# A change to a kernel

A Trainium2 kernel in raw Bass. Each change is traced through the code before it is run; then its result is given, and at the end why.

## The inputs

From the reference program:

~~~python
kernel_name = 'mk_dlrm_tower_d1_rec_r8_8ceab6'
~~~

The reference program's inputs, by name, type and shape:

~~~text
dense_ctx: float32 [512, 16]
ids: int32 [512, 27]
tbl_0: float32 [1250, 128]
tbl_1: float32 [1250, 128]
tbl_2: float32 [1000, 128]
tbl_3: float32 [1000, 128]
tbl_4: float32 [125000, 128]
tbl_5: float32 [12500, 128]
tbl_6: float32 [1000, 128]
tbl_7: float32 [1000, 128]
tbl_8: float32 [1250, 128]
tbl_9: float32 [12500, 128]
tbl_10: float32 [1000, 128]
tbl_11: float32 [1000, 128]
tbl_12: float32 [12500, 128]
tbl_13: float32 [1250, 128]
tbl_14: float32 [12500, 128]
tbl_15: float32 [1000, 128]
tbl_16: float32 [12500, 128]
tbl_17: float32 [12500, 128]
tbl_18: float32 [1000, 128]
tbl_19: float32 [1250, 128]
tbl_20: float32 [1250, 128]
tbl_21: float32 [1000, 128]
tbl_22: float32 [12500, 128]
tbl_23: float32 [1250, 128]
tbl_24: float32 [12500, 128]
tbl_25: float32 [1000, 128]
tbl_26: float32 [1250, 128]
W_top1: float32 [367, 512]
b_top1: float32 [512]
W_top2: float32 [512, 256]
b_top2: float32 [256]
W_top3: float32 [256, 1]
~~~

## The kernel

This version passes the check below.

~~~python
import numpy as np
TABLE_ROWS = [1250, 1250, 1000, 1000, 125000, 12500, 1000, 1000, 1250, 12500, 1000, 1000, 12500, 1250,
              12500, 1000, 12500, 12500, 1000, 1250, 1250, 1000, 12500, 1250, 12500, 1000, 1250]
FEATURES = len(TABLE_ROWS)
BATCH, EMBED, DENSE, HID1, HID2 = 512, 128, 16, 512, 256
PICKED_ROWS = 1000
PICKED = [f for f, rows in enumerate(TABLE_ROWS) if rows == PICKED_ROWS][:7]
FETCHED = [f for f in range(FEATURES) if f not in PICKED]
SLOTS = FETCHED + PICKED
PICKS = len(PICKED)
QUAD = 32
GROUP = 32
GROUPS = BATCH // GROUP
PER_FETCH = 128 // GROUP
FETCHES = len(FETCHED) // PER_FETCH
TILE = 128
TILES = BATCH // TILE
GROUPS_PER_TILE = TILE // GROUP
SET = 4
SETS = GROUP // SET
BLOCK = 9
BLOCKS = FEATURES // BLOCK
PLACES = 2 * BLOCK - 1
QUAD_PLACES = [(0, 5), (5, 8), (8, 13), (13, PLACES)]
STEPS = max(b - a for a, b in QUAD_PLACES)
FREE_QUADS = [c for c, (a, b) in enumerate(QUAD_PLACES) if b - a < STEPS]
DENSE_QUAD, DENSE_STEP = 3, STEPS - 1
WARM_UPS = 11
ORDER = """p0 p1 p2 t0 p3 t1 p4 t2 p5 t3 p6 t4 t5
           d0 d1 t6 d2 d3 t7 d4 u0 v0 t8 d5 x0 d6 y0 t9 d7 d8 t10 d9 u1 v1 t11 d10 x1 d11 y1
           t12 d12 u2 t13 d13 v2 t14 d14 x2 y2 t15 d15 u3 v3 x3 y3""".split()
TURNS_AMONG_PICKS = 6
PICK_K = 125
PICK_CHUNKS = PICKED_ROWS // PICK_K
CHUNKS1, CHUNKS2 = HID1 // 128, HID2 // 128
RAW_RING = 6
TABLE_RING = 3
def build(nc, table, fetch_ids, pick_ids, pick_tables, dense, w1, b1, w2, b2, w3, y):
    import concourse.bass as bass
    from concourse import mybir
    from contextlib import ExitStack
    F32, F32R, I32 = mybir.dt.float32, mybir.dt.float32r, mybir.dt.int32
    ALU, ACT = mybir.AluOpType, mybir.ActivationFunctionType
    ctx = ExitStack()
    with ctx:
        def sb(name, shape, dt=F32):
            return ctx.enter_context(nc.sbuf_tensor(name, shape, dt))
        def pb(name, shape):
            return ctx.enter_context(nc.psum_tensor(name, shape, F32))
        def sem(name):
            return ctx.enter_context(nc.semaphore(name))
        ids_sb = sb("ids_sb", [128, 2 * GROUPS * FETCHES + PICK_CHUNKS], I32)
        rows_sb = sb("rows_sb", [128, GROUPS * FETCHES], I32)
        raw = sb("raw", [128, RAW_RING, FETCHES, EMBED])
        pick_ids_sb = sb("pick_ids_sb", [128, PICKS, BATCH], I32)
        pick_rows_sb = sb("pick_rows_sb", [128, PICK_CHUNKS])
        tab = sb("tab", [128, TABLE_RING, PICK_CHUNKS * EMBED])
        tab_hi = sb("tab_hi", [128, TABLE_RING, PICK_CHUNKS * EMBED], F32R)
        tab_lo = sb("tab_lo", [128, TABLE_RING, PICK_CHUNKS * EMBED], F32R)
        onehot = sb("onehot", [128, PICK_CHUNKS, BATCH], F32R)
        emb = sb("emb", [128, BATCH, QUAD])
        dots = sb("dots", [128, STEPS, BATCH])
        w1_sb = sb("w1_sb", [128, STEPS, HID1])
        w2_sb = sb("w2_sb", [128, CHUNKS1, HID2])
        w3_sb = sb("w3_sb", [128, CHUNKS2])
        b1_sb = sb("b1_sb", [128, CHUNKS1])
        b2_sb = sb("b2_sb", [128, CHUNKS2])
        ident = sb("ident", [128, 128])
        h1 = sb("h1", [128, CHUNKS1, TILE])
        h2 = sb("h2", [128, CHUNKS2, TILE])
        y_sb = sb("y_sb", [1, BATCH])
        turn_ps = pb("turn_ps", [128, 2, 512])
        dots_ps = pb("dots_ps", [128, 4, 512])
        acc_ps = pb("acc_ps", [128, 2, 512])
        ids_in = sem("ids_in")
        rows_ready = sem("rows_ready")
        ident_ready = sem("ident_ready")
        raw_in = [sem(f"raw_in{r}") for r in range(RAW_RING)]
        pick_rows_ready = sem("pick_rows_ready")
        pick_ids_in = [sem(f"pick_ids_in{n}") for n in range(PICKS)]
        tab_in = [sem(f"tab_in{r}") for r in range(TABLE_RING)]
        hi_ready = sem("hi_ready")
        lo_ready = sem("lo_ready")
        onehot_ready = sem("onehot_ready")
        onehot_used = sem("onehot_used")
        pick_out = sem("pick_out")
        turned_a = sem("turned_a")
        turned_b = sem("turned_b")
        turn_out_a = sem("turn_out_a")
        turn_out_b = sem("turn_out_b")
        pad_zero = sem("pad_zero")
        free_zero = sem("free_zero")
        dense_in = sem("dense_in")
        w1_in = sem("w1_in")
        w23_in = sem("w23_in")
        dotted = sem("dotted")
        dots_out_act = sem("dots_out_act")
        dots_out_dve = sem("dots_out_dve")
        layer1_a = sem("layer1_a")
        layer1_b = sem("layer1_b")
        h1_a = sem("h1_a")
        h1_b = sem("h1_b")
        layer2_a = sem("layer2_a")
        layer2_b = sem("layer2_b")
        h2_a = sem("h2_a")
        h2_b = sem("h2_b")
        layer3_done = sem("layer3_done")
        y_ready = sem("y_ready")
        y_written = sem("y_written")
        FIRST_FETCHES = 3
        DOTS_OUTS = 2 * BLOCKS
        kinds = {"p": "pick", "t": "turn", "d": "dots", "u": "layer1_first", "v": "layer1_second", "x": "layer2", "y": "layer3"}
        order = [(kinds[x[0]], int(x[1:])) for x in ORDER]
        COLS = SET * FEATURES
        def turn_out(engine_copy, g, bank):
            a, b = (0, FIRST_FETCHES) if bank == 0 else (FIRST_FETCHES, FETCHES)
            src = turn_ps[:, bank, 0:(b - a) * 128].rearrange("p (f s) -> p f s", s=GROUP)
            dst = emb[:, g * GROUP:(g + 1) * GROUP, PER_FETCH * a:PER_FETCH * b].rearrange("p s f -> p f s")
            return engine_copy(dst, src)
        def dots_out(engine, engine_copy, g, samples, out):
            half = 2 * (g % 2)
            for turn, block in enumerate(reversed(range(BLOCKS))):
                rows = QUAD if block == BLOCKS - 1 else BLOCK * (block + 1)
                for at, s in enumerate(samples):
                    if turn >= 1:
                        engine.wait_ge(out, DOTS_OUTS * g + 2 * (turn - 1) + at + 1)
                    for c, (k0, k1) in enumerate(QUAD_PLACES):
                        j = FEATURES * s + (BLOCK * block + 1 + k0) % FEATURES
                        src = dots_ps[QUAD * s:QUAD * s + rows, half:half + 2, 0:4 * COLS].rearrange(
                            "p b (q x) -> p b q x", q=4)[:, :, :, j:j + k1 - k0]
                        dst = dots[QUAD * c:QUAD * c + rows, 0:k1 - k0, g * GROUP:(g + 1) * GROUP].rearrange(
                            "p t (b q s) -> p b q t s", b=2, q=4)[:, :, :, :, s]
                        last = engine_copy(dst, src)
                    last.then_inc(out, 1)
        def load_table(queue, n):
            rows = pick_tables[n].rearrange("(p c) d -> p (c d)", c=PICK_CHUNKS)
            queue.dma_start(tab[0:120, n % TABLE_RING, :], rows[0:120, :]).then_inc(tab_in[n % TABLE_RING], 16)
            queue.dma_start(tab[120:PICK_K, n % TABLE_RING, :], rows[120:PICK_K, :]).then_inc(tab_in[n % TABLE_RING], 16)
        block = ctx.enter_context(nc.Block())
        @block.sync
        def _(sp):
            sp.dma_start(ids_sb[:, :], fetch_ids).then_inc(ids_in, 16)
            for n in range(PICKS):
                sp.dma_start(pick_ids_sb[:, n, :], pick_ids[n:n + 1, :].broadcast_to([128, BATCH])).then_inc(pick_ids_in[n], 16)
                if n >= TABLE_RING:
                    sp.wait_ge(lo_ready, n - TABLE_RING + 1)
                    sp.wait_ge(hi_ready, n - TABLE_RING + 1)
                load_table(sp, n)
                if n == 2:
                    sp.dma_start(w1_sb[:, :, :], w1).then_inc(w1_in, 16)
            sp.dma_start(w2_sb[:, :, :], w2.rearrange("(c p) n -> p c n", p=128)).then_inc(w23_in, 16)
            sp.dma_start(w3_sb[:, :], w3).then_inc(w23_in, 16)
            sp.dma_start(b1_sb[:, :], b1).then_inc(w23_in, 16)
            sp.dma_start(b2_sb[:, :], b2).then_inc(w23_in, 16)
            sp.wait_ge(free_zero, len(FREE_QUADS))
            sp.dma_start(dots[DENSE_QUAD * QUAD:DENSE_QUAD * QUAD + DENSE, DENSE_STEP, :], dense).then_inc(dense_in, 16)
            sp.wait_ge(y_ready, TILES)
            sp.dma_start(y, y_sb[:, :]).then_inc(y_written, 16)
            sp.wait_ge(y_written, 16)
        @block.gpsimd
        def _(pool):
            nc.gpsimd.memset(ident[:, :], 0.0).then_inc(ident_ready, 1)
            pool.wait_ge(ident_ready, 1)
            nc.gpsimd.affine_select(out=ident[:, :], in_=ident[:, :], compare_op=ALU.not_equal, fill=1.0, base=0,
                                    pattern=[[-1, 128]], channel_multiplier=1).then_inc(ident_ready, 1)
            pool.wait_ge(ident_ready, 2)
            for i, c in enumerate(FREE_QUADS):
                if i >= 1:
                    pool.wait_ge(free_zero, i)
                k0, k1 = QUAD_PLACES[c]
                nc.gpsimd.memset(dots[QUAD * c:QUAD * (c + 1), k1 - k0:STEPS, :], 0.0).then_inc(free_zero, 1)
            pool.wait_ge(rows_ready, 1)
            for g in range(GROUPS):
                if g >= RAW_RING:
                    pool.wait_ge(turned_b, g - RAW_RING + 1)
                for k in range(FETCHES):
                    at = g * FETCHES + k
                    pool.indirect_dma_start(raw[:, g % RAW_RING, k, :], None, table,
                                            bass.IndirectOffsetOnAxis(rows_sb[:, at:at + 1], 0)).then_inc(
                                                raw_in[g % RAW_RING], 16)
        @block.vector
        def _(dve):
            nc.vector.memset(emb[:, :, FEATURES:QUAD], 0.0).then_inc(pad_zero, 1)
            dve.wait_ge(ids_in, 16)
            fetched = GROUPS * FETCHES
            nc.vector.tensor_tensor(rows_sb[:, :], ids_sb[:, 0:fetched], ids_sb[:, fetched:2 * fetched], ALU.add).then_inc(rows_ready, 1)
            nc.vector.tensor_copy(pick_rows_sb[:, :], ids_sb[:, 2 * fetched:2 * fetched + PICK_CHUNKS]).then_inc(pick_rows_ready, 1)
            dve.wait_ge(pick_rows_ready, 1)
            for kind, n in order:
                if kind == "pick":
                    dve.wait_ge(pick_ids_in[n], 16)
                    for c in range(PICK_CHUNKS):
                        if n >= 1:
                            dve.wait_ge(onehot_used, (n - 1) * PICK_CHUNKS + c + 1)
                        nc.vector.tensor_scalar(onehot[0:PICK_K, c, :], pick_ids_sb[0:PICK_K, n, :],
                                                pick_rows_sb[0:PICK_K, c:c + 1], None, ALU.is_equal).then_inc(onehot_ready, 1)
                        if c == (PICK_CHUNKS - 1 if n == 0 else 0):
                            dve.wait_ge(hi_ready, n + 1)
                            dve.wait_ge(tab_in[n % TABLE_RING], 32 * (n // TABLE_RING + 1))
                            if n >= TABLE_RING:
                                dve.wait_ge(onehot_used, PICK_CHUNKS * (n - TABLE_RING + 1))
                            nc.vector.tensor_tensor(tab_lo[0:PICK_K, n % TABLE_RING, :], tab[0:PICK_K, n % TABLE_RING, :],
                                                    tab_hi[0:PICK_K, n % TABLE_RING, :].bitcast(F32), ALU.subtract).then_inc(lo_ready, 1)
                elif kind == "turn" and n >= TURNS_AMONG_PICKS:
                    dve.wait_ge(turned_b, n + 1)
                    turn_out(nc.vector.tensor_copy, n, 1).then_inc(turn_out_b, 1)
                elif kind == "dots":
                    dve.wait_ge(dotted, n + 1)
                    dots_out(dve, nc.vector.tensor_copy, n, (2, 3), dots_out_dve)
                elif kind == "layer1_second":
                    if n == 0:
                        dve.wait_ge(w23_in, 64)
                    if n >= 1:
                        dve.wait_ge(layer2_b, n)
                    dve.wait_ge(layer1_b, n + 1)
                    for m in (2, 3):
                        last = nc.vector.tensor_scalar(h1[:, m, :], acc_ps[:, 1, 128 * (m - 2):128 * (m - 1)],
                                                       b1_sb[:, m:m + 1], 0.0, ALU.add, ALU.max)
                    last.then_inc(h1_b, 1)
                elif kind == "layer2":
                    if n >= 1:
                        dve.wait_ge(layer3_done, n)
                    dve.wait_ge(layer2_b, n + 1)
                    nc.vector.tensor_scalar(h2[:, 1, :], acc_ps[:, 1, 0:TILE], b2_sb[:, 1:2], 0.0, ALU.add, ALU.max).then_inc(h2_b, 1)
        @block.scalar
        def _(act):
            def high_half(n):
                act.wait_ge(tab_in[n % TABLE_RING], 32 * (n // TABLE_RING + 1))
                if n >= TABLE_RING:
                    act.wait_ge(onehot_used, PICK_CHUNKS * (n - TABLE_RING + 1))
                nc.scalar.copy(tab_hi[0:PICK_K, n % TABLE_RING, :], tab[0:PICK_K, n % TABLE_RING, :]).then_inc(hi_ready, 1)
            def pick_out_of_psum(n):
                act.wait_ge(onehot_used, PICK_CHUNKS * (n + 1))
                nc.scalar.copy(emb[:, :, len(FETCHED) + n], acc_ps[:, n % 2, :]).then_inc(pick_out, 1)
            for i, (kind, n) in enumerate(order):
                if i >= 1 and order[i - 1] == ("pick", PICKS - 1):
                    pick_out_of_psum(PICKS - 1)
                if kind == "pick":
                    if n == 0:
                        high_half(0)
                    if n + 1 < PICKS:
                        high_half(n + 1)
                    if n >= 1:
                        pick_out_of_psum(n - 1)
                elif kind == "turn":
                    act.wait_ge(turned_a, n + 1)
                    turn_out(nc.scalar.copy, n, 0).then_inc(turn_out_a, 1)
                    if n < TURNS_AMONG_PICKS:
                        act.wait_ge(turned_b, n + 1)
                        turn_out(nc.scalar.copy, n, 1).then_inc(turn_out_b, 1)
                elif kind == "dots":
                    act.wait_ge(dotted, n + 1)
                    dots_out(act, nc.scalar.copy, n, (0, 1), dots_out_act)
                elif kind == "layer1_first":
                    if n == 0:
                        act.wait_ge(w23_in, 64)
                    if n >= 1:
                        act.wait_ge(layer2_b, n)
                    act.wait_ge(layer1_a, n + 1)
                    for m in (0, 1):
                        last = nc.scalar.activation(h1[:, m, :], acc_ps[:, 0, 128 * m:128 * (m + 1)], ACT.Relu,
                                                    bias=b1_sb[:, m:m + 1])
                    last.then_inc(h1_a, 1)
                elif kind == "layer2":
                    if n >= 1:
                        act.wait_ge(layer3_done, n)
                    act.wait_ge(layer2_a, n + 1)
                    nc.scalar.activation(h2[:, 0, :], acc_ps[:, 0, 0:TILE], ACT.Relu, bias=b2_sb[:, 0:1]).then_inc(h2_a, 1)
                elif kind == "layer3":
                    act.wait_ge(layer3_done, n + 1)
                    nc.scalar.copy(y_sb[:, n * TILE:(n + 1) * TILE], acc_ps[0:1, 0, 0:TILE]).then_inc(y_ready, 1)
        @block.tensor
        def _(pe):
            def layer1(n, half):
                for m in (2 * half, 2 * half + 1):
                    for t in range(STEPS):
                        last = nc.tensor.matmul(acc_ps[:, half, 128 * (m % 2):128 * (m % 2 + 1)],
                                                w1_sb[:, t, 128 * m:128 * (m + 1)], dots[:, t, n * TILE:(n + 1) * TILE],
                                                start=t == 0, stop=t == STEPS - 1)
                return last
            pe.wait_ge(ident_ready, 2)
            for _ in range(WARM_UPS):
                nc.tensor.matmul(turn_ps[:, 1, 0:128], ident[:, :], ident[:, :], start=True, stop=True)
            for kind, n in order:
                if kind == "pick":
                    pe.wait_ge(hi_ready, n + 1)
                    if n >= 1:
                        pe.wait_ge(lo_ready, n + 1)
                    if n >= 2:
                        pe.wait_ge(pick_out, n - 1)
                    passes = [[(tab_hi, c)] for c in range(PICK_CHUNKS)] + [[(tab_lo, c)] for c in range(PICK_CHUNKS)]
                    if n >= 1:
                        passes = [[(tab_hi, c), (tab_lo, c)] for c in range(PICK_CHUNKS)]
                    for products in passes:
                        for part, c in products:
                            if part is tab_hi:
                                pe.wait_ge(onehot_ready, n * PICK_CHUNKS + c + 1)
                            elif n == 0 and c == 0:
                                pe.wait_ge(lo_ready, 1)
                            last = nc.tensor.matmul(acc_ps[:, n % 2, :], part[0:PICK_K, n % TABLE_RING, EMBED * c:EMBED * (c + 1)],
                                                    onehot[0:PICK_K, c, :], start=part is tab_hi and c == 0,
                                                    stop=part is tab_lo and c == PICK_CHUNKS - 1)
                        if part is tab_lo:
                            last.then_inc(onehot_used, 1)
                elif kind == "turn":
                    pe.wait_ge(raw_in[n % RAW_RING], 16 * FETCHES * (n // RAW_RING + 1))
                    if n >= 1:
                        pe.wait_ge(turn_out_a, n)
                    for k in range(FETCHES):
                        if k == FIRST_FETCHES and n >= 1:
                            pe.wait_ge(turn_out_b, n)
                        bank, at = (0, k) if k < FIRST_FETCHES else (1, k - FIRST_FETCHES)
                        last = nc.tensor.transpose(turn_ps[:, bank, 128 * at:128 * (at + 1)], raw[:, n % RAW_RING, k, :], ident[:, :])
                        if k == FIRST_FETCHES - 1:
                            last.then_inc(turned_a, 1)
                    last.then_inc(turned_b, 1)
                elif kind == "dots":
                    if n == 0:
                        pe.wait_ge(pad_zero, 1)
                        pe.wait_ge(pick_out, PICKS)
                    pe.wait_ge(turn_out_a, n + 1)
                    pe.wait_ge(turn_out_b, n + 1)
                    if n >= 2:
                        pe.wait_ge(dots_out_act, DOTS_OUTS * (n - 1))
                        pe.wait_ge(dots_out_dve, DOTS_OUTS * (n - 1))
                    for q in range(SETS):
                        at = n * GROUP + SET * q
                        bank = 2 * (n % 2) + q // 4
                        last = nc.tensor.matmul(dots_ps[:, bank, COLS * (q % 4):COLS * (q % 4 + 1)],
                                                emb[:, at:at + SET, :].rearrange("p s f -> p (s f)"),
                                                emb[:, at:at + SET, 0:FEATURES], start=True, stop=True)
                    last.then_inc(dotted, 1)
                elif kind == "layer1_first":
                    done = DOTS_OUTS * GROUPS_PER_TILE * (n + 1)
                    pe.wait_ge(dots_out_act, done)
                    pe.wait_ge(dots_out_dve, done)
                    if n == 0:
                        pe.wait_ge(w1_in, 16)
                        pe.wait_ge(dense_in, 16)
                    if n >= 1:
                        pe.wait_ge(y_ready, n)
                        pe.wait_ge(h2_b, n)
                    layer1(n, 0).then_inc(layer1_a, 1)
                elif kind == "layer1_second":
                    layer1(n, 1).then_inc(layer1_b, 1)
                elif kind == "layer2":
                    pe.wait_ge(h1_a, n + 1)
                    if n == 0:
                        pe.wait_ge(w23_in, 64)
                    for m in range(CHUNKS2):
                        for k in range(CHUNKS1):
                            if m == 0 and k == 2:
                                pe.wait_ge(h1_b, n + 1)
                            last = nc.tensor.matmul(acc_ps[:, m, 0:TILE], w2_sb[:, k, 128 * m:128 * (m + 1)],
                                                    h1[:, k, :], start=k == 0, stop=k == CHUNKS1 - 1)
                        last.then_inc((layer2_a, layer2_b)[m], 1)
                else:
                    for k in range(CHUNKS2):
                        pe.wait_ge((h2_a, h2_b)[k], n + 1)
                        last = nc.tensor.matmul(acc_ps[0:1, 0, 0:TILE], w3_sb[:, k:k + 1], h2[:, k, :],
                                                start=k == 0, stop=k == CHUNKS2 - 1)
                    last.then_inc(layer3_done, 1)
def kernel(**inputs):
    import concourse.bacc as bacc
    from concourse import mybir
    from concourse.bass_utils import run_bass_kernel_spmd
    tables = [np.ascontiguousarray(inputs[f"tbl_{f}"]) for f in range(FEATURES)]
    ids = np.ascontiguousarray(inputs["ids"])
    fetch_ids = ids[:, FETCHED].reshape(GROUPS, GROUP, FETCHES, PER_FETCH).transpose(3, 1, 0, 2).reshape(128, -1)
    starts = np.concatenate([[0], np.cumsum([TABLE_ROWS[f] for f in FETCHED])[:-1]]).astype(np.int32)
    base = np.broadcast_to(starts.reshape(1, 1, FETCHES, PER_FETCH), (GROUPS, GROUP, FETCHES, PER_FETCH))
    pick_rows = np.arange(128 * PICK_CHUNKS, dtype=np.int32).reshape(128, PICK_CHUNKS)
    W1 = np.ascontiguousarray(inputs["W_top1"])
    w1 = np.zeros((4, QUAD, STEPS, HID1), W1.dtype)
    for i in range(FEATURES):
        for c, (k0, k1) in enumerate(QUAD_PLACES):
            for k in range(k0, k1):
                j = (i // BLOCK * BLOCK + 1 + k) % FEATURES
                if j // BLOCK != i // BLOCK or j > i:
                    lo, hi = sorted((SLOTS[i], SLOTS[j]))
                    w1[c, i, k - k0] = W1[hi * (hi - 1) // 2 + lo]
    w1[DENSE_QUAD, 0:DENSE, DENSE_STEP] = W1[FEATURES * (FEATURES - 1) // 2:]
    arrays = {
        "table": np.concatenate([tables[f] for f in FETCHED]),
        "fetch_ids": np.concatenate([fetch_ids, base.transpose(3, 1, 0, 2).reshape(128, -1), pick_rows], axis=1),
        "pick_ids": ids[:, PICKED].T,
        **{f"pick_table{n}": tables[f] for n, f in enumerate(PICKED)},
        "dense": inputs["dense_ctx"].T,
        "w1": w1.reshape(128, STEPS, HID1),
        "b1": inputs["b_top1"].reshape(CHUNKS1, 128).T,
        "w2": inputs["W_top2"],
        "b2": inputs["b_top2"].reshape(CHUNKS2, 128).T,
        "w3": inputs["W_top3"].reshape(CHUNKS2, 128).T,
    }
    arrays = {k: np.ascontiguousarray(a) for k, a in arrays.items()}
    nc = bacc.Bacc("TRN2", target_bir_lowering=False, num_devices=1)
    ap = {k: nc.dram_tensor(f"in_{k}", a.shape, mybir.dt.from_np(a.dtype), kind="ExternalInput").ap() for k, a in arrays.items()}
    y = nc.dram_tensor("out_y", (1, BATCH), mybir.dt.float32, kind="ExternalOutput").ap()
    build(nc, ap["table"], ap["fetch_ids"], ap["pick_ids"], [ap[f"pick_table{n}"] for n in range(PICKS)],
          ap["dense"], ap["w1"], ap["b1"], ap["w2"], ap["b2"], ap["w3"], y)
    r = run_bass_kernel_spmd(nc, [{f"in_{k}": a for k, a in arrays.items()}], core_ids=[0])
    return r.results[0]["out_y"].reshape(BATCH, 1)
~~~

## The check

Each version is built for the chip and then run in the instruction-level simulator with its race detector on. The run must end, and the outputs must be finite and agree with the reference within bounds. A version can fail by a data race, a semaphore race, a deadlock, NaN or inf, wrong values, a read of memory that it has not written, or a refusal by the build. The simulator fills memory that was never written with NaN and refuses most reads of bytes that still belong to an earlier tile.

## Change 1, to the kernel above

~~~diff
--- before.py
+++ after.py
@@ -27,8 +27,8 @@
 DENSE_QUAD, DENSE_STEP = 3, STEPS - 1
 WARM_UPS = 11
 ORDER = """p0 p1 p2 t0 p3 t1 p4 t2 p5 t3 p6 t4 t5
-           d0 d1 t6 d2 d3 t7 d4 u0 v0 t8 d5 x0 d6 y0 t9 d7 d8 t10 d9 u1 v1 t11 d10 x1 d11 y1
-           t12 d12 u2 t13 d13 v2 t14 d14 x2 y2 t15 d15 u3 v3 x3 y3""".split()
+           d0 d1 d2 t6 d3 d4 t7 u0 v0 d5 t8 d6 x0 t9 d7 t10 y0 d8 u1 d9 t11 v1 d10 t12 x1 d11 y1
+           d12 t13 u2 v2 t14 d13 x2 t15 d14 d15 y2 z3""".split()
 TURNS_AMONG_PICKS = 6
 PICK_K = 125
 PICK_CHUNKS = PICKED_ROWS // PICK_K
@@ -66,6 +66,7 @@
         b1_sb = sb("b1_sb", [128, CHUNKS1])
         b2_sb = sb("b2_sb", [128, CHUNKS2])
         ident = sb("ident", [128, 128])
+        zero = sb("zero", [128, 1, 1])
         h1 = sb("h1", [128, CHUNKS1, TILE])
         h2 = sb("h2", [128, CHUNKS2, TILE])
         y_sb = sb("y_sb", [1, BATCH])
@@ -74,6 +75,7 @@
         acc_ps = pb("acc_ps", [128, 2, 512])
         ids_in = sem("ids_in")
         rows_ready = sem("rows_ready")
+        zero_ready = sem("zero_ready")
         ident_ready = sem("ident_ready")
         raw_in = [sem(f"raw_in{r}") for r in range(RAW_RING)]
         pick_rows_ready = sem("pick_rows_ready")
@@ -108,23 +110,30 @@
         y_ready = sem("y_ready")
         y_written = sem("y_written")
         FIRST_FETCHES = 3
-        DOTS_OUTS = 2 * BLOCKS
-        kinds = {"p": "pick", "t": "turn", "d": "dots", "u": "layer1_first", "v": "layer1_second", "x": "layer2", "y": "layer3"}
+        ACT_PARTS = [(0, (0, 1, 2, 3)), (1, (0, 1, 2, 3)), (2, (0,))]
+        DVE_PARTS = [(2, (1, 2, 3)), (3, (0, 1, 2, 3))]
+        ACT_OUTS, DVE_OUTS = BLOCKS * len(ACT_PARTS), BLOCKS * len(DVE_PARTS)
+        kinds = {"p": "pick", "t": "turn", "d": "dots", "u": "layer1_first", "v": "layer1_second",
+                 "x": "layer2", "y": "layer3",
+                 "z": "last_tile"}
         order = [(kinds[x[0]], int(x[1:])) for x in ORDER]
         COLS = SET * FEATURES
+        def last_h1_ps(m):
+            return (acc_ps, turn_ps)[m // 2][:, m % 2, 0:TILE]
         def turn_out(engine_copy, g, bank):
             a, b = (0, FIRST_FETCHES) if bank == 0 else (FIRST_FETCHES, FETCHES)
             src = turn_ps[:, bank, 0:(b - a) * 128].rearrange("p (f s) -> p f s", s=GROUP)
             dst = emb[:, g * GROUP:(g + 1) * GROUP, PER_FETCH * a:PER_FETCH * b].rearrange("p s f -> p f s")
             return engine_copy(dst, src)
-        def dots_out(engine, engine_copy, g, samples, out):
+        def dots_out(engine, engine_copy, g, parts, out):
             half = 2 * (g % 2)
             for turn, block in enumerate(reversed(range(BLOCKS))):
                 rows = QUAD if block == BLOCKS - 1 else BLOCK * (block + 1)
-                for at, s in enumerate(samples):
+                for at, (s, quads) in enumerate(parts):
                     if turn >= 1:
-                        engine.wait_ge(out, DOTS_OUTS * g + 2 * (turn - 1) + at + 1)
-                    for c, (k0, k1) in enumerate(QUAD_PLACES):
+                        engine.wait_ge(out, (BLOCKS * g + turn - 1) * len(parts) + at + 1)
+                    for c in quads:
+                        k0, k1 = QUAD_PLACES[c]
                         j = FEATURES * s + (BLOCK * block + 1 + k0) % FEATURES
                         src = dots_ps[QUAD * s:QUAD * s + rows, half:half + 2, 0:4 * COLS].rearrange(
                             "p b (q x) -> p b q x", q=4)[:, :, :, j:j + k1 - k0]
@@ -159,6 +168,8 @@
             sp.wait_ge(y_written, 16)
         @block.gpsimd
         def _(pool):
+            nc.gpsimd.memset(zero[:, :, :], 0.0).then_inc(zero_ready, 1)
+            pool.wait_ge(zero_ready, 1)
             nc.gpsimd.memset(ident[:, :], 0.0).then_inc(ident_ready, 1)
             pool.wait_ge(ident_ready, 1)
             nc.gpsimd.affine_select(out=ident[:, :], in_=ident[:, :], compare_op=ALU.not_equal, fill=1.0, base=0,
@@ -180,7 +191,8 @@
                                                 raw_in[g % RAW_RING], 16)
         @block.vector
         def _(dve):
-            nc.vector.memset(emb[:, :, FEATURES:QUAD], 0.0).then_inc(pad_zero, 1)
+            def dve_relu(dst, src, bias):
+                return nc.vector.tensor_scalar(dst, src, bias, 0.0, ALU.add, ALU.max)
             dve.wait_ge(ids_in, 16)
             fetched = GROUPS * FETCHES
             nc.vector.tensor_tensor(rows_sb[:, :], ids_sb[:, 0:fetched], ids_sb[:, fetched:2 * fetched], ALU.add).then_inc(rows_ready, 1)
@@ -206,7 +218,7 @@
                     turn_out(nc.vector.tensor_copy, n, 1).then_inc(turn_out_b, 1)
                 elif kind == "dots":
                     dve.wait_ge(dotted, n + 1)
-                    dots_out(dve, nc.vector.tensor_copy, n, (2, 3), dots_out_dve)
+                    dots_out(dve, nc.vector.tensor_copy, n, DVE_PARTS, dots_out_dve)
                 elif kind == "layer1_second":
                     if n == 0:
                         dve.wait_ge(w23_in, 64)
@@ -214,16 +226,28 @@
                         dve.wait_ge(layer2_b, n)
                     dve.wait_ge(layer1_b, n + 1)
                     for m in (2, 3):
-                        last = nc.vector.tensor_scalar(h1[:, m, :], acc_ps[:, 1, 128 * (m - 2):128 * (m - 1)],
-                                                       b1_sb[:, m:m + 1], 0.0, ALU.add, ALU.max)
+                        last = dve_relu(h1[:, m, :], acc_ps[:, 1, 128 * (m - 2):128 * (m - 1)], b1_sb[:, m:m + 1])
                     last.then_inc(h1_b, 1)
                 elif kind == "layer2":
                     if n >= 1:
                         dve.wait_ge(layer3_done, n)
                     dve.wait_ge(layer2_b, n + 1)
-                    nc.vector.tensor_scalar(h2[:, 1, :], acc_ps[:, 1, 0:TILE], b2_sb[:, 1:2], 0.0, ALU.add, ALU.max).then_inc(h2_b, 1)
+                    dve_relu(h2[:, 1, :], acc_ps[:, 1, 0:TILE], b2_sb[:, 1:2]).then_inc(h2_b, 1)
+                elif kind == "last_tile":
+                    dve.wait_ge(layer2_b, n)
+                    for i, m in enumerate((1, 3)):
+                        dve.wait_ge(layer1_b, n + 1 + i)
+                        dve_relu(h1[:, m, :], last_h1_ps(m), b1_sb[:, m:m + 1]).then_inc(h1_b, 1)
+                    dve.wait_ge(layer3_done, n)
+                    dve.wait_ge(layer2_b, n + 1)
+                    dve_relu(h2[:, 1, :], dots_ps[:, 1, 0:TILE], b2_sb[:, 1:2]).then_inc(h2_b, 1)
         @block.scalar
         def _(act):
+            def act_relu(dst, src, bias):
+                return nc.scalar.activation(dst, src, ACT.Relu, bias=bias)
+            def y_out_of_psum(n):
+                act.wait_ge(layer3_done, n + 1)
+                nc.scalar.copy(y_sb[:, n * TILE:(n + 1) * TILE], acc_ps[0:1, 0, 0:TILE]).then_inc(y_ready, 1)
             def high_half(n):
                 act.wait_ge(tab_in[n % TABLE_RING], 32 * (n // TABLE_RING + 1))
                 if n >= TABLE_RING:
@@ -232,6 +256,8 @@
             def pick_out_of_psum(n):
                 act.wait_ge(onehot_used, PICK_CHUNKS * (n + 1))
                 nc.scalar.copy(emb[:, :, len(FETCHED) + n], acc_ps[:, n % 2, :]).then_inc(pick_out, 1)
+            act.wait_ge(zero_ready, 1)
+            nc.scalar.copy(emb[:, :, FEATURES:QUAD], zero.broadcast_to([128, BATCH, QUAD - FEATURES])).then_inc(pad_zero, 1)
             for i, (kind, n) in enumerate(order):
                 if i >= 1 and order[i - 1] == ("pick", PICKS - 1):
                     pick_out_of_psum(PICKS - 1)
@@ -250,7 +276,7 @@
                         turn_out(nc.scalar.copy, n, 1).then_inc(turn_out_b, 1)
                 elif kind == "dots":
                     act.wait_ge(dotted, n + 1)
-                    dots_out(act, nc.scalar.copy, n, (0, 1), dots_out_act)
+                    dots_out(act, nc.scalar.copy, n, ACT_PARTS, dots_out_act)
                 elif kind == "layer1_first":
                     if n == 0:
                         act.wait_ge(w23_in, 64)
@@ -258,26 +284,44 @@
                         act.wait_ge(layer2_b, n)
                     act.wait_ge(layer1_a, n + 1)
                     for m in (0, 1):
-                        last = nc.scalar.activation(h1[:, m, :], acc_ps[:, 0, 128 * m:128 * (m + 1)], ACT.Relu,
-                                                    bias=b1_sb[:, m:m + 1])
+                        last = act_relu(h1[:, m, :], acc_ps[:, 0, 128 * m:128 * (m + 1)], b1_sb[:, m:m + 1])
                     last.then_inc(h1_a, 1)
                 elif kind == "layer2":
                     if n >= 1:
                         act.wait_ge(layer3_done, n)
                     act.wait_ge(layer2_a, n + 1)
-                    nc.scalar.activation(h2[:, 0, :], acc_ps[:, 0, 0:TILE], ACT.Relu, bias=b2_sb[:, 0:1]).then_inc(h2_a, 1)
+                    act_relu(h2[:, 0, :], acc_ps[:, 0, 0:TILE], b2_sb[:, 0:1]).then_inc(h2_a, 1)
                 elif kind == "layer3":
-                    act.wait_ge(layer3_done, n + 1)
-                    nc.scalar.copy(y_sb[:, n * TILE:(n + 1) * TILE], acc_ps[0:1, 0, 0:TILE]).then_inc(y_ready, 1)
+                    y_out_of_psum(n)
+                elif kind == "last_tile":
+                    act.wait_ge(layer2_b, n)
+                    for i, m in enumerate((0, 2)):
+                        act.wait_ge(layer1_a, n + 1 + i)
+                        act_relu(h1[:, m, :], last_h1_ps(m), b1_sb[:, m:m + 1]).then_inc(h1_a, 1)
+                    act.wait_ge(layer3_done, n)
+                    act.wait_ge(layer2_a, n + 1)
+                    act_relu(h2[:, 0, :], dots_ps[:, 0, 0:TILE], b2_sb[:, 0:1]).then_inc(h2_a, 1)
+                    y_out_of_psum(n)
         @block.tensor
         def _(pe):
-            def layer1(n, half):
-                for m in (2 * half, 2 * half + 1):
-                    for t in range(STEPS):
-                        last = nc.tensor.matmul(acc_ps[:, half, 128 * (m % 2):128 * (m % 2 + 1)],
-                                                w1_sb[:, t, 128 * m:128 * (m + 1)], dots[:, t, n * TILE:(n + 1) * TILE],
-                                                start=t == 0, stop=t == STEPS - 1)
+            def layer1(n, m, out):
+                for t in range(STEPS):
+                    last = nc.tensor.matmul(out, w1_sb[:, t, 128 * m:128 * (m + 1)], dots[:, t, n * TILE:(n + 1) * TILE],
+                                            start=t == 0, stop=t == STEPS - 1)
                 return last
+            def layer2(k, m, out):
+                return nc.tensor.matmul(out, w2_sb[:, k, 128 * m:128 * (m + 1)], h1[:, k, :], start=k == 0, stop=k == CHUNKS1 - 1)
+            def layer3(n):
+                for k in range(CHUNKS2):
+                    pe.wait_ge((h2_a, h2_b)[k], n + 1)
+                    last = nc.tensor.matmul(acc_ps[0:1, 0, 0:TILE], w3_sb[:, k:k + 1], h2[:, k, :], start=k == 0, stop=k == CHUNKS2 - 1)
+                last.then_inc(layer3_done, 1)
+            def tile_dots_out(n):
+                pe.wait_ge(dots_out_act, ACT_OUTS * GROUPS_PER_TILE * (n + 1))
+                pe.wait_ge(dots_out_dve, DVE_OUTS * GROUPS_PER_TILE * (n + 1))
+                if n >= 1:
+                    pe.wait_ge(y_ready, n)
+                    pe.wait_ge(h2_b, n)
             pe.wait_ge(ident_ready, 2)
             for _ in range(WARM_UPS):
                 nc.tensor.matmul(turn_ps[:, 1, 0:128], ident[:, :], ident[:, :], start=True, stop=True)
@@ -321,8 +365,8 @@
                     pe.wait_ge(turn_out_a, n + 1)
                     pe.wait_ge(turn_out_b, n + 1)
                     if n >= 2:
-                        pe.wait_ge(dots_out_act, DOTS_OUTS * (n - 1))
-                        pe.wait_ge(dots_out_dve, DOTS_OUTS * (n - 1))
+                        pe.wait_ge(dots_out_act, ACT_OUTS * (n - 1))
+                        pe.wait_ge(dots_out_dve, DVE_OUTS * (n - 1))
                     for q in range(SETS):
                         at = n * GROUP + SET * q
                         bank = 2 * (n % 2) + q // 4
@@ -331,18 +375,17 @@
                                                 emb[:, at:at + SET, 0:FEATURES], start=True, stop=True)
                     last.then_inc(dotted, 1)
                 elif kind == "layer1_first":
-                    done = DOTS_OUTS * GROUPS_PER_TILE * (n + 1)
-                    pe.wait_ge(dots_out_act, done)
-                    pe.wait_ge(dots_out_dve, done)
+                    tile_dots_out(n)
                     if n == 0:
                         pe.wait_ge(w1_in, 16)
                         pe.wait_ge(dense_in, 16)
-                    if n >= 1:
-                        pe.wait_ge(y_ready, n)
-                        pe.wait_ge(h2_b, n)
-                    layer1(n, 0).then_inc(layer1_a, 1)
+                    for m in (0, 1):
+                        last = layer1(n, m, acc_ps[:, 0, 128 * m:128 * (m + 1)])
+                    last.then_inc(layer1_a, 1)
                 elif kind == "layer1_second":
-                    layer1(n, 1).then_inc(layer1_b, 1)
+                    for m in (2, 3):
+                        last = layer1(n, m, acc_ps[:, 1, 128 * (m - 2):128 * (m - 1)])
+                    last.then_inc(layer1_b, 1)
                 elif kind == "layer2":
                     pe.wait_ge(h1_a, n + 1)
                     if n == 0:
@@ -351,15 +394,21 @@
                         for k in range(CHUNKS1):
                             if m == 0 and k == 2:
                                 pe.wait_ge(h1_b, n + 1)
-                            last = nc.tensor.matmul(acc_ps[:, m, 0:TILE], w2_sb[:, k, 128 * m:128 * (m + 1)],
-                                                    h1[:, k, :], start=k == 0, stop=k == CHUNKS1 - 1)
+                            last = layer2(k, m, acc_ps[:, m, 0:TILE])
                         last.then_inc((layer2_a, layer2_b)[m], 1)
+                elif kind == "layer3":
+                    layer3(n)
                 else:
-                    for k in range(CHUNKS2):
-                        pe.wait_ge((h2_a, h2_b)[k], n + 1)
-                        last = nc.tensor.matmul(acc_ps[0:1, 0, 0:TILE], w3_sb[:, k:k + 1], h2[:, k, :],
-                                                start=k == 0, stop=k == CHUNKS2 - 1)
-                    last.then_inc(layer3_done, 1)
+                    tile_dots_out(n)
+                    for m in range(CHUNKS1):
+                        layer1(n, m, last_h1_ps(m)).then_inc((layer1_a, layer1_b)[m % 2], 1)
+                    for k in range(CHUNKS1):
+                        pe.wait_ge((h1_a, h1_b)[k % 2], n + 1 + k // 2)
+                        for m in range(CHUNKS2):
+                            last = layer2(k, m, dots_ps[:, m, 0:TILE])
+                            if k == CHUNKS1 - 1:
+                                last.then_inc((layer2_a, layer2_b)[m], 1)
+                    layer3(n)
 def kernel(**inputs):
     import concourse.bacc as bacc
     from concourse import mybir
~~~

### Trace

1. The diff in order.
- `ORDER` is rewritten; tile 3's `u3 v3 x3 y3` become `z3`.
- New SBUF tensor `zero` [128,1,1] and semaphore `zero_ready`.
- `DOTS_OUTS` is replaced by `ACT_PARTS`/`DVE_PARTS` and counts `ACT_OUTS`, `DVE_OUTS`; `dots_out` takes (sample, quads) pairs; reads `dots_ps`, writes `dots`.
- `last_h1_ps` maps m=0..3 to acc banks 0, 1 and turn banks 0, 1.
- Pool memsets `zero`; the DVE memset of `emb[:, :, 27:32]` becomes an ACT copy that raises `pad_zero`.
- DVE, ACT and PE get `last_tile` branches touching `h1`, `h2`, acc, turn and dots PSUM.
- PE's layer helpers are refactored and the dots waits use the new counts.

2. Order. Does any item precede something it needs? d0 to d5 follow t0 to t5; d6 follows t6, d8 follows t8, d11 follows t11, d13 follows t13, d15 follows t15. u0 follows d3, u1 follows d7 and y0, u2 follows d11 and y1, z3 follows d15 and y2. x1 waits `layer3_done >= 1` from y0, and x2 waits for 2 from y1. The PE, ACT and DVE lists use the same sequence, and every cross-engine wait names an earlier item or an earlier stage of the same item. No cycle appears.

3. `dots_out` counts. ACT_OUTS = 3*3 = 9 and DVE_OUTS = 3*2 = 6. In group 0, ACT's turn 0 increments to 1, 2, 3. Turn 1, part 0 waits `(0+1-1)*3+0+1` = 1, and part 2 waits 3. Turn 2, part 0 waits 4. Group 15, turn 2, part 2 waits (45+1)*3+3 = 141, the increment of turn 1, part 2. The final total is 144. DVE's last wait is (45+1)*2+2 = 94, with a total of 96. Each overwrite of smaller row ranges therefore waits for the same part in the preceding turn, and the ScalarE and VectorE queues are FIFO.

4. PE reuse of `dots_ps`. d2 waits ACT 9 and DVE 6, which is all of group 0. d15 waits 9*14 = 126 and 84, which is all of groups 0 to 13, including 13 in the same half. Tile 0 waits 36 and 24; tile 3 waits 144 and 96. Both constants agree with the emitted counts.

5. Sample 2 is split. ACT copies quad place 0 to `dots` partitions 0-31; DVE copies places 1 to 3 to partitions 32-63, 64-95 and 96-127. Do the writes overlap? The quads differ, so they do not. Every (s, c) pair of the 16 appears once: ACT 4+4+1, DVE 3+4. No value is left unwritten.

6. The reads in that split deserve care. Both engines read `dots_ps[QUAD * s:QUAD * s + rows, half:half + 2, ...]` with s=2, that is PSUM partitions 64 and up in the same two banks. Formerly ACT stayed on partitions 0-63 and DVE on 64-127. Does anything order ACT's third part against DVE's first? Both wait only on `dotted` and on their own `out`, so nothing does. The Trainium skill's PSUM page states that ScalarE and VectorE reads of the same bank and quadrant in the same cycle collide on silicon. The reads may overlap: ACT reaches s=2 after eight copies, about when DVE starts its second turn on s=2. As a memory race, two reads change no bytes, and both follow the PE write through `dotted` and precede the next PE write through step 4. Whether the simulator treats concurrent reads as a bank conflict is not shown. This stays an open risk.

7. Padding. Who writes `zero` first? Pool: `memset(zero...).then_inc(zero_ready, 1)`; ACT waits `zero_ready >= 1` before copying. The source is `zero.broadcast_to([128, BATCH, QUAD - FEATURES])`, a step-0 read with shape [128,512,5], matching `emb[:, :, 27:32]`. Partitions stay in dim 0, and ACT reads and writes SBUF legally. The call is made on the tensor itself where other lines slice first; the printed lines do not show the method, and nothing marks it illegal. PE's first read of those columns is d0, behind `pe.wait_ge(pad_zero, 1)`. Other `emb` writes stop at column 26. Removing the DVE memset removes no wait; DVE's next instruction reads only `ids_sb`.

8. z3 on PE, layer 1. `tile_dots_out(3)` waits 144, 96, `y_ready >= 3` and `h2_b >= 3`. The write to acc bank 0 follows ACT's copy of y2; bank 1 follows DVE's read for h2 of tile 2. Are the turn banks free? t15's outputs were awaited at d15: `turn_out_a >= 16` and `turn_out_b >= 16`, and PE runs d15 before z3. `layer1_a` goes to 4 (m=0) and 5 (m=2), `layer1_b` to 4 (m=1) and 5 (m=3). Each m owns a bank, so ACT reading acc 0 does not share a bank with PE writing acc 1 or the turn banks.

9. z3 on ACT and DVE. Both wait `layer2_b >= 3` before overwriting `h1`; x2's final matmul raises it, and matmuls complete in program order, so all reads of `h1` are done. ACT now writes chunk 2, formerly DVE's: PE had waited `h1_b >= 3` before x2's reads, so the write-after-write is ordered transitively. Chunk 1 on DVE is ordered through `h1_a >= 3`. ACT takes m=0 at 4 and m=2 at 5; DVE takes m=1 and m=3 likewise.

10. Layer 2 of z3. k=0 waits `h1_a >= 4`, k=1 `h1_b >= 4`, k=2 `h1_a >= 5`, k=3 `h1_b >= 5`. These counts match the increments. Outputs go to dots banks 0 and 1. d14's data there are fully read under the 144/96 waits. The two accumulation groups interleave, but in different banks, so `start` at k=0 of one does not clear the other's bits. `layer2_a` and `layer2_b` reach 4. ACT reads bank 0 after its last matmul while PE writes only bank 1.

11. Layer 3 of z3. ACT and DVE wait `layer3_done >= 3` before rewriting `h2`, raised by y2. PE waits `h2_a >= 4` before its k=0 matmul and `h2_b >= 4` before its k=1 matmul, both into acc bank 0, whose h1 reader finished under `h1_a >= 4`. ACT copies after `layer3_done >= 4`, making `y_ready` 4, which sync awaits as `TILES`. No output column stays unwritten.

12. Earlier tiles under the new order. Between u0 and x0 only d5, t8 and d6 intervene, none touching acc. u1 and v1 are split by d9 and t11; v1's bank 1 is covered by u1's `h2_b >= 1`. x1 overwrites bank 0 after `h1_a >= 2`. `turn_out_b` still passes from ACT (t5, value 6) to DVE (t6), since PE awaits 6 before raising `turned_b` to 7. The raw ring keeps its `turned_b` waits.

13. Every count, buffer reuse and value path closes. The riskiest new access is the shared read of sample 2's bank and quadrant in step 6: as byte accesses it closes by `dotted` before and the 9/6 waits after, while as a bank conflict it stays possible. The second, smaller risk is `zero.broadcast_to`. The forecast is a pass, with a bank-conflict report as the main alternative.

Verdict before the run: it passes the check (chance of passing: 60 in 100).

### Result

The version failed with a data race.

~~~text
PsumBankConflict: PSUM bank conflict (core 0): Activation READ(dots_ps) and the earlier DVE READ(dots_ps) both use PSUM bank 2, partitions 64-95, and nothing orders them: the earlier instruction is DVE instruction #68 and engine Activation is only synchronized with DVE instructions through #65.
Prior Instruction I-501 : DVE TensorCopy out=[dt.float32@dots_set+245762:[[2560, 32], [4, 8], [512, 4]]] in=[dt.float32@dots_ps_set+131131:[[2048, 32], [512, 2], [108, 4], [1, 4]]]  update:S[dots_out_dve]++1
Current Instruction I-1031 : ACT TensorCopy out=[dt.float32@dots_set+2:[[2560, 32], [4, 8], [512, 5]]] in=[dt.float32@dots_ps_set+131145:[[2048, 32], [512, 2], [108, 4], [1, 5]]]  update:S[dots_out_act]++1
~~~

## Trying a fix

Step 6 found this: I-501 on DVE, `dots_ps` bank 2, partitions 64-95, is its sample 2 read; I-1031 on Activation is the read added by `(2, (0,))`. DVE #68 lies beyond #65. The repair must order both engines' sample 2 reads in every block turn.

~~~diff
--- before.py
+++ after.py
@@ -133,4 +133,8 @@
                     if turn >= 1:
                         engine.wait_ge(out, (BLOCKS * g + turn - 1) * len(parts) + at + 1)
+                    if s == 2 and out is dots_out_act:
+                        engine.wait_ge(dots_out_dve, DVE_OUTS * g + len(DVE_PARTS) * turn + 1)
+                    if s == 2 and out is dots_out_dve and turn >= 1:
+                        engine.wait_ge(dots_out_act, ACT_OUTS * g + len(ACT_PARTS) * turn)
                     for c in quads:
                         k0, k1 = QUAD_PLACES[c]
~~~

ACT reads sample 2 only after DVE's `6*g + 2*turn + 1`, and DVE's next turn waits for ACT's `9*g + 3*turn`, so the reads alternate; reuse two groups later is covered by PE. The waits form a chain without a cycle, and the 9 to 7 split of the copies stays. The remaining risk is a fault later in the run, in `last_tile`, that this one hid. Chance of passing: 88 in 100.

The patched version passed the check.

The run confirms that the added waits close the conflict and that `last_tile` hid no second fault; the patched version was not run on a chip. The try's "`dots_ps` bank 2" is not exact: the message numbers the banks of PSUM, and its offset 131131 is 64 * 2048 + 59, which lies at index 0 of `dots_ps`, so both reads belong to an even group, in its first block turn; the output offsets, 2 and 245762 = 96 * 2560 + 2, start at column 2 of `dots`, which makes it group 0. It cures the fault and keeps the split, giving up the overlap of the sample 2 copies. "The repair must order both engines' sample 2 reads" is too strong: giving all of sample 2 back to DVE in the part lists would also separate the quadrants, but would undo the split.

## Why change 1 failed

The rule that decides the case is in the Trainium skill's PSUM page and in the message: two engines on one bank and 32-partition quadrant collide, reads against reads included. Before the change the samples were divided `(0, 1)` and `(2, 3)`, so ACT and DVE never shared a quadrant within a group. That page reports status 1004 and mostly wrong data for colliding ScalarE and VectorE reads, so a chip would be harmed when these overlap in time (not run).

The trace in hindsight. Step 6 located the pair and the missing order, then went wrong in its weighing: "Whether the simulator treats concurrent reads as a bank conflict is not shown. This stays an open risk." It leaned on "two reads change no bytes", which is the test for a memory race, whereas the PSUM page cited in that very step counts read against read.

Step 13 repeated the error by closing the pair "as byte accesses" and forecasting a pass.

What would have settled it: `half:half + 2` is the same expression on both engines, s=2 stands in both part lists, and the only shared wait is `dotted`. Step 6 itself had noted that the former division kept the partitions apart.

The other risk named, `zero.broadcast_to`, was no fault: the patched version keeps that line and passes. The counts in steps 3 and 4 hold. Step 12 has a harmless slip: v0 also lies between u0 and x0 and writes acc bank 1, so "only d5, t8 and d6 intervene" is not exact.

To carry over. When work on PSUM is re-split between ScalarE and VectorE, list the bank and 32-partition quadrant of each engine's PSUM reads and writes: disjoint SBUF destinations do not help, and unordered accesses by two engines to one bank and quadrant are a conflict, two reads included.
